# A change to a kernel

A Trainium2 kernel in Tile. Each change is traced through the code before it is run; then its result is given, and at the end why.

## The kernel

This version passes the check below. Parts that the changes do not touch are left out, as marked.

~~~python
from contextlib import ExitStack
import concourse.bass as bass
import concourse.tile as tile
from concourse import mybir
from concourse.bass import ds
from concourse.masks import make_identity
from concourse._compat import with_exitstack
F32 = mybir.dt.float32
I32 = mybir.dt.int32
BF16 = mybir.dt.bfloat16
FP16 = mybir.dt.float16
F32R = mybir.dt.float32r
AF = mybir.ActivationFunctionType
ALU = mybir.AluOpType
AX = mybir.AxisListType
ENG = mybir.EngineType
P = 128
D = 64
L = 3
T = 4
CH = T * P
BIG = 1.0e30
M_INIT = -1.0e20
NONE = 1.0e6
EPS = 1e-5
W = 32
BITS = 5
FAR = 2.0**100
GS = 4
LB = 4
FB = 4
BW = 6
BINS = 2 * LB
QUARTERS = P // W
PAIR = 2 * LB
NP = BINS * BW
GC = 16
ROWS = 8
STRIDE = W // 2
BACK = 8
PICKED = (1, 2, 2)
LEAD = 4
def slot(j):
    return j % 2 * (LB // 2) + j // 2
# ... lines 45 to 64 left out
):
    nc = tc.nc
    N = out.shape[0]
    NB = x.shape[0] // P
    NC = dst.shape[0]
    GS = 4
    groups = [(g, min(GS, NB - g)) for g in range(0, NB, GS)]
    J = -(-NC * NB // P)
    const = ctx.enter_context(tc.tile_pool(name="const", bufs=1))
    dram = ctx.enter_context(tc.tile_pool(name="dram", bufs=1, space=bass.MemoryType.DRAM))
    state = ctx.enter_context(tc.tile_pool(name="state", bufs=1))
    psum = ctx.enter_context(tc.tile_pool(name="psum", bufs=2, space=bass.MemoryType.PSUM))
    def ps(tag):
        return psum.tile([P, 512], F32, tag=tag, name=f"ps_{tag}")
    ident = const.tile([P, P], F32, name="ident")
    make_identity(nc, ident)
    wcat = const.tile([D, L, 3 * D], F32, name="wcat")
    bcat = const.tile([P, L, 3 * D], F32, name="bcat")
# ... lines 83 to 86 left out
    wq = const.tile([D, L, D], F32, name="wq")
    nc.sync.dma_start(wq, Wq.rearrange("l i o -> i l o"))
    bqT = const.tile([D, L], F32, name="bqT")
    with nc.allow_non_contiguous_dma(reason="three columns"):
        nc.scalar.dma_start(bqT, bq.rearrange("l o -> o l"))
    we = const.tile([D, L, D], F32, name="we")
    nc.sync.dma_start(we, We.rearrange("l i o -> i l o"))
    ev = const.tile([P, L, D], F32, name="ev")
    nc.sync.dma_start(ev[D:P], We.rearrange("l i o -> i l o"))
    eq = const.tile([D, L, P], F32, name="eq")
# ... lines 97 to 102 left out
    gb = const.tile([P, L - 1, 2, D], F32, name="gb")
    nc.scalar.dma_start(gb[:, :, 0, :], gamma.partition_broadcast(P))
    nc.scalar.dma_start(gb[:, :, 1, :], beta.partition_broadcast(P))
    eps = const.tile([P, 1], F32, name="eps")
    nc.vector.memset(eps, EPS)
    src_sb = const.tile([P, NC * T], I32, name="src_sb")
    nc.scalar.dma_start(src_sb, src)
    y = state.tile([P, NB, D], F32, name="y")
    nc.sync.dma_start(y, x.rearrange("(b p) d -> p b d", p=P))
    sk = state.tile([P, NB, D], F32, name="sk")
    qq = state.tile([P, NB * P], F32, name="qq")
    acc = state.tile([P, NB * P], F32, name="acc")
    meta = state.tile([P, NB, 3], F32, name="meta")
    pairs = dram.tile([P * J, 2], I32, name="pairs")
    n_pairs = const.tile([1, 1], I32, name="n_pairs")
    with tc.tile_pool(name="plan", bufs=1) as plan:
        NK = -(-NC // P)
        rows = plan.tile([P, NK, CH], I32, name="rows")
        first = plan.tile([P, NK], F32, name="first")
        last = plan.tile([P, NK], F32, name="last")
# ... lines 123 to 130 left out
        base = plan.tile([P, NB], F32, name="base")
        nc.gpsimd.iota(base, pattern=[[P, NB]], base=0, channel_multiplier=0, allow_small_or_imprecise_dtypes=True)
        chunk = plan.tile([P, NK], F32, name="chunk")
        nc.gpsimd.iota(chunk, pattern=[[P, NK]], base=0, channel_multiplier=1, allow_small_or_imprecise_dtypes=True)
        c_lo = plan.tile([P, NK], F32, name="c_lo")
        nc.vector.tensor_scalar(c_lo, chunk, -NONE, None, ALU.add)
        c_hi = plan.tile([P, NK], F32, name="c_hi")
        nc.vector.tensor_scalar(c_hi, chunk, 1.0, None, ALU.add)
        p_lo, p_hi = ps("a"), ps("s")
        for k in range(NK):
            has = plan.tile([P, NB], F32, tag="has", bufs=2, name="has")
            nc.vector.tensor_scalar(has, base, first[:, k : k + 1], None, ALU.is_gt)
            nc.vector.scalar_tensor_tensor(has, base, last[:, k : k + 1], has, ALU.is_le, ALU.mult)
            for col, p in ((c_lo, p_lo), (c_hi, p_hi)):
                m = plan.tile([P, NB], F32, tag="m", bufs=4, name="m")
                nc.vector.tensor_scalar(m, has, col[:, k : k + 1], None, ALU.mult)
                nc.tensor.transpose(p[:NB, k * P : (k + 1) * P], m, ident)
        span = plan.tile([NB, 3], F32, name="span")
# ... lines 149 to 153 left out
        ones = plan.tile([NB, P], F32, name="ones")
        nc.vector.memset(ones, 1.0)
        spread = plan.tile([NB, 2, P], F32, name="spread")
        nc.vector.tensor_scalar(spread[:, 0, :], ones, span[:, 0:1], None, ALU.mult)
        nc.vector.tensor_scalar(spread[:, 1, :], ones, span[:, 2:3], None, ALU.mult)
        upto = plan.tile([NB, NB], F32, name="upto")
# ... lines 160 to 166 left out
        end = plan.tile([P, NB], F32, name="end")
        nc.vector.tensor_copy(end, p_end[:, :NB])
        shift = plan.tile([P, NB], F32, name="shift")
        nc.vector.tensor_copy(shift, p_first[:, :NB])
        step = plan.tile([P, NB], F32, name="step")
# ... lines 172 to 174 left out
        pair = plan.tile([P, J], F32, name="pair")
        nc.gpsimd.iota(pair, pattern=[[1, J]], base=0, channel_multiplier=J, allow_small_or_imprecise_dtypes=True)
        of_b = plan.tile([P, J], F32, name="of_b")
        nc.vector.memset(of_b, 0.0)
        of_c = plan.tile([P, J], F32, name="of_c")
        nc.vector.tensor_scalar(of_c, pair, shift[:, 0:1], None, ALU.add)
        for b in range(NB - 1):
            past = plan.tile([P, J], F32, tag="past", bufs=2, name="past")
# ... lines 183 to 185 left out
        both = plan.tile([P, J, 2], I32, name="both")
# ... lines 187 to 199 left out
    def norm(pool, t, i):
        stat = pool.tile([P, NB], F32, tag="stat", name="stat", bufs=2)
        sq = pool.tile([P, NB, D], F32, tag="sq", name="sq", bufs=1)
# ... lines 203 to 206 left out
        var = pool.tile([P, NB], F32, tag="stat", name="var", bufs=2)
# ... lines 208 to 214 left out
    for layer in range(L):
        table = dram.tile([NB * P, 2 * D], F32, name=f"table{layer}")
        with tc.tile_pool(name=f"node{layer}", bufs=2) as work:
            for g, n in groups:
# ... lines 219 to 221 left out
                xT = work.tile([D, GS * P], F32, name="xT")
# ... lines 223 to 225 left out
                qT = work.tile([D, GS * P], F32, name="qT")
# ... lines 227 to 230 left out
                kv = work.tile([P, GS, 2 * D], F32, name="kv")
# ... lines 232 to 249 left out
        with tc.tile_pool(name=f"ahead{layer}", bufs=1) as ahead, tc.tile_pool(name=f"edge{layer}", bufs=2) as work:
            def load(pipe, iv):
                c = nc.values_load(
                    pairs[ds(iv, 1), 1:2],
                    engines=(ENG.SP, ENG.Pool),
                    min_val=0,
                    max_val=NC - 1,
                    skip_runtime_bounds_check_because="pairs of a block run from its first chunk to its last",
                )
                feat = pipe.intermediate_tile([P, T, 3 * D], F32, name="feat")
                to = pipe.intermediate_tile([P, CH], I32, name="to")
                idx = pipe.intermediate_tile([P, T], I32, name="idx")
                nc.gpsimd.tensor_copy(idx, src_sb[:, ds(c * T, T)])
                for t in range(T):
                    nc.gpsimd.indirect_dma_start(
                        out=feat[:, t, : 2 * D],
                        out_offset=None,
                        in_=table[:, :],
                        in_offset=bass.IndirectOffsetOnAxis(ap=idx[:, t : t + 1], axis=0),
                    )
                nc.sync.dma_start(to, dst[ds(c, 1), :].to_broadcast([P, CH]))
                nc.sync.dma_start(feat[:, :, 2 * D :], ea[ds(c, 1)].rearrange("o (t p) d -> p (o t) d", p=P))
                return feat, to, idx
            def attend(pipe, iv, loaded):
# ... lines 274 to 281 left out
                cur = work.tile([P, 3], F32, name="cur", bufs=3)
                nc.vector.tensor_copy(cur, meta[:, ds(b, 1), :])
                q = work.tile([P, P], F32, name="q", bufs=3)
# ... lines 285 to 288 left out
                featT = work.tile([P, CH], F32, name="featT")
# ... lines 290 to 292 left out
                score = work.tile([P, CH], F32, name="score")
                nc.vector.tensor_scalar(score, to, cur[:, 0:1], -BIG, ALU.not_equal, ALU.mult)
                new = work.tile([P, 2], F32, name="new", bufs=3)
# ... lines 296 to 305 left out
                neg = work.tile([P, 1], F32, name="neg", bufs=3)
                nc.vector.tensor_scalar(neg, new[:, 0:1], -1.0, None, ALU.mult)
                keep = work.tile([P, 1], F32, name="keep", bufs=3)
                nc.scalar.activation(keep, cur[:, 1:2], AF.Exp, bias=neg)
                total_p = work.tile([P, 1], F32, name="total_p", bufs=3)
                prob = work.tile([P, CH], F32, name="prob")
# ... lines 312 to 315 left out
                probT = work.tile([P, CH], F32, name="probT")
# ... lines 317 to 329 left out
        with tc.tile_pool(name=f"post{layer}", bufs=2) as work:
            inv = work.tile([P, NB], F32, name="inv", bufs=1)
            nc.vector.tensor_scalar(inv, meta[:, :, 2], 1.0e-30, None, ALU.max)
            nc.vector.reciprocal(inv, inv)
            for g, n in groups:
                w = work.tile([P, GS, P], F32, name="w")
# ... lines 336 to 344 left out
                wT = work.tile([P, GS * P], F32, name="wT")
# ... lines 346 to 360 left out
    with tc.tile_pool(name="end", bufs=1) as work:
        x0 = work.tile([P, NB, D], F32, name="x0")
        nc.sync.dma_start(x0, x.rearrange("(b p) d -> p b d", p=P))
        top = work.tile([P, NB], F32, name="top")
        nc.vector.tensor_reduce(top, y, AX.X, ALU.max)
        nc.vector.tensor_tensor(y, y, top.unsqueeze(2).to_broadcast([P, NB, D]), ALU.subtract)
        ex = work.tile([P, NB, D], F32, name="ex")
        nc.scalar.activation(ex, y, AF.Exp)
        lse = work.tile([P, NB], F32, name="lse")
# ... lines 370 to 399 left out
):
    nc = tc.nc
    N = out.shape[0]
    NB = x.shape[0] // P
    NC = dst.shape[0]
    NK = -(-NC // P)
    R = P + 2
# ... lines 407 to 420 left out
    const = ctx.enter_context(tc.tile_pool(name="const", bufs=1))
    dram = ctx.enter_context(tc.tile_pool(name="dram", bufs=1, space=bass.MemoryType.DRAM))
    state = ctx.enter_context(tc.tile_pool(name="state", bufs=1))
    psum = ctx.enter_context(tc.tile_pool(name="psum", bufs=2, space=bass.MemoryType.PSUM))
    inputs = ctx.enter_context(tc.tile_pool(name="inputs", bufs=1))
    picks = ctx.enter_context(tc.tile_pool(name="picks", bufs=3))
    feats = ctx.enter_context(tc.tile_pool(name="feats", bufs=FB))
    turns = ctx.enter_context(tc.tile_pool(name="turns", bufs=1))
    ahead = ctx.enter_context(tc.tile_pool(name="ahead", bufs=3))
    work = ctx.enter_context(tc.tile_pool(name="work", bufs=2))
    small = ctx.enter_context(tc.tile_pool(name="small", bufs=3))
    gates = ctx.enter_context(tc.tile_pool(name="gates", bufs=4 * LB))
    nodes = ctx.enter_context(tc.tile_pool(name="nodes", bufs=2))
    first_layer = ctx.enter_context(ExitStack())
    sorts = first_layer.enter_context(tc.tile_pool(name="sorts", bufs=2))
    def ps(tag):
        return psum.tile([P, 512], F32, tag=tag, name=f"ps_{tag}", bufs={"a": 2, "x": 2}.get(tag, 1))
    NT = NC // LB
    U0 = LEAD
    assert NP < NB and NT % 2 == 0 and U0 % 2 == 0
    EARLY = PICKED[0] * QUARTERS * BW
    rows_now = inputs.tile([P, NB, D], F32, name="rows_now")
    halves = {0: inputs.tile([P, EARLY, 2, D], F32R, name="halves")}
    start = turns.tile([P, NK * CH], F32, name="start")
    def placed(layer, k):
        return k < NT and (layer > 0 or k >= U0)
    def picked(layer, k):
        return PICKED[layer] if placed(layer, k) else 0
    eaS = dram.tile([NC, D, CH], F32, name="eaS")
    eaP = dram.tile([NT, P, LB * T * D], F32, name="eaP")
    toS = dram.tile([NT, P, CH], BF16, name="toS")
    keyS = dram.tile([NT // 2, 2 * QUARTERS, 2, LB, W], FP16, name="keyS")
    xts = [x] + [dram.tile([NB * P, D], F32, name=f"x{i}") for i in range(1, L)]
    HEAD = U0 * LB * T
    src_a = const.tile([P, HEAD], I32, name="src_a")
    nc.sync.dma_start(src_a, src[:, :HEAD])
    src_b = const.tile([P, NC * T], I32, name="src_b")
    loaded = {}
    def fetch(layer, k):
        c0, m = batches[k]
        feat = feats.tile([P, LB * T * 2 * D], F32, name="feat")
# ... lines 462 to 473 left out
    def gather(layer, k, c, index, i):
        feat = loaded[layer, k]
        for t in range(picked(layer, k), T):
            nc.gpsimd.indirect_dma_start(
                out=feat[:, c, t, 0],
                out_offset=None,
                in_=xts[layer][:, :],
                in_offset=bass.IndirectOffsetOnAxis(ap=index[:, i + t : i + t + 1], axis=0),
            )
    def indices(layer, k, c):
        c0, _ = batches[k]
        if not layer and k < U0:
            return src_a, (c0 + c) * T
        return src_b, (c0 + c) * T
    def gather_all(layer, k):
        for c in range(batches[k][1]):
            gather(layer, k, c, *indices(layer, k, c))
    pending = []
    def await_turn(layer, k):
        pending.extend((layer, k, c) for c in range(batches[k][1]))
    def release(layer, upto, copy=nc.vector.tensor_copy):
        while pending and pending[0][0] == layer and pending[0][1] * LB + pending[0][2] < upto:
            layer, k, c = pending.pop(0)
            index, i = indices(layer, k, c)
            gate = gates.tile([P, T], I32, name="gate")
            copy(gate, index[:, i : i + T])
            gather(layer, k, c, gate, 0)
    ident = const.tile([P, P], F32, name="ident")
    make_identity(nc, ident)
    count = const.tile([P, 1], F32, name="count")
    nc.gpsimd.iota(count, pattern=[[0, 1]], base=0, channel_multiplier=1, allow_small_or_imprecise_dtypes=True)
    spot = const.tile([P, T], F32, name="spot")
    nc.gpsimd.iota(spot, pattern=[[P, T]], base=2 * P + 1, channel_multiplier=1, allow_small_or_imprecise_dtypes=True)
    ruler = const.tile([P, CH], FP16, name="ruler")
    nc.gpsimd.iota(ruler, pattern=[[1, CH]], base=0, channel_multiplier=0, allow_small_or_imprecise_dtypes=True)
    rank = const.tile([P, BW], F32, name="rank")
    nc.gpsimd.iota(rank, pattern=[[P, BW]], base=0, channel_multiplier=1, allow_small_or_imprecise_dtypes=True)
    edges = const.tile([P, BINS + 1], F32, name="edges")
# ... lines 512 to 526 left out
    bqT = const.tile([D, L], F32, name="bqT")
    bkT = const.tile([D, L], F32, name="bkT")
# ... lines 529 to 531 left out
    ws = const.tile([D, L, D + 1], F32, name="ws")
    nc.scalar.dma_start(ws[:, :, :D], Ws.rearrange("l i o -> i l o"))
    sb = const.tile([P, L, D + 1], F32, name="sb")
    nc.scalar.dma_start(sb[:, :, :D], bs.partition_broadcast(P))
    def enter(g, n):
        y = rows_now[:, g : g + n]
        nc.sync.dma_start(y, x[g * P : (g + n) * P, :].rearrange("(j p) d -> p j d", p=P))
        return y
    def rows_of(g, n):
        y = nodes.tile([P, GS, D], F32, name="xr")[:, :n]
        nc.sync.dma_start(y, x[g * P : (g + n) * P, :].rearrange("(j p) d -> p j d", p=P))
        return y
# ... lines 544 to 548 left out
    spans = dram.tile([NK * P, 2], F32, name="spans")
    places = dram.tile([NC, BITS + 1, CH], BF16, name="places")
    base = const.tile([1, len(batches)], I32, name="base")
    spare_row = nodes.tile([P, 2, GS, R], F32, name="both", bufs=1).rearrange("p h j c -> p (h j c)")
    assert 5 * NC <= 4 * GS * R and NC <= GS * P
    ends = spare_row[0:1, : 2 * NC].rearrange("o (c two) -> o c two", two=2)
    span = const.tile([P, NK, 2], F32, name="span")
    low = const.tile([P, NK + 1], F32, name="low")
    tables = [dram.tile([(NB + 1) * P + BACK, R], F32, name=f"part{h}") for h in range(2)]
    empty = const.tile([P, R], F32, name="empty")
    qq = dram.tile([P, (NB + 1) * P + BACK], F32, name="qq")
    sk = state.tile([P, NB, D + 1], F32, name="sk")
    eps = const.tile([P, 1], F32, name="eps")
    def locate(k, m):
        half = CH // 2
        for i in range(2):
            at = slice(k * CH + i * half, k * CH + (i + 1) * half)
            room = nodes.tile([P, 2, GS, P], F32, name="w", bufs=1).rearrange("p h j c -> p (h j c)")
# ... lines 567 to 577 left out
    own = const.tile([P, 1], F32, name="own")
    nc.vector.tensor_copy(own, count)
    bit = const.tile([P, BITS + 1], F32, name="bit")
# ... lines 581 to 587 left out
    code = const.tile([P, LB * (BITS + 1)], F32, name="code")
# ... lines 589 to 596 left out
    codeT = const.tile([P, P], BF16, name="codeT")
    nc.vector.memset(codeT, 0.0)
    nc.vector.tensor_scalar(codeT[: LB * (BITS + 1)], pc[: LB * (BITS + 1), :P], FAR, None, ALU.mult)
    tos = [const.tile([P, CH], BF16, name=f"to{i}") for i in range(2)]
    for to in tos:
# ... lines 602 to 617 left out
    fours = sorts.tile([P, 2 * T * D], F32, name="eN", bufs=1)
# ... lines 619 to 627 left out
    def mask_out(k):
        n = min(P, NC - k * P)
        nc.vector.tensor_scalar(
            start[:n, k * CH : (k + 1) * CH], rows[k][:n], float(N), low[:n, k : k + 1], ALU.min, ALU.subtract
        )
    eq = const.tile([D, L, P], F32, name="eq")
    be = const.tile([P, L], F32, name="be")
    def widen(i):
# ... lines 636 to 638 left out
        room = sorts.tile([P, 2 * T * D], F32, name="eN", bufs=1)
# ... lines 640 to 657 left out
    def judge():
        for _ in range(3):
            yield
        first, last = ends[:, :, 0], ends[:, :, 1]
        odd = nodes.tile([P, GS * P], F32, name="wT", bufs=1)[0:1].bitcast(BF16)[:, : 2 * NC]
        odd = odd.rearrange("o (k c) -> o k c", k=2)
# ... lines 664 to 693 left out
    ve = const.tile([P, L, D], F32, name="ve")
    bvb = const.tile([P, L, D], F32, name="bvb")
    gb = const.tile([P, L - 1, 2, D], F32, name="gb")
    ROW_ONE, ROW_P, ROW_H, ROW_B = BITS, BITS + 1, BITS + 2, BITS + 3
    assert NT * LB <= NC and U0 >= 1
    NG = -(-NT * LB // GC)
    few = const.tile([P, NG], F32, name="few")
    fewest = const.tile([1, NG], F32, name="fewest")
    worst = const.tile([1, 1], F32, name="worst")
    tri = const.tile([P, P], BF16, name="tri")
    ones = const.tile([P, P], BF16, name="ones")
    keyc = const.tile([P, LB], BF16, name="keyc")
    pickc = const.tile([P, LB], BF16, name="pickc")
    twice = const.tile([P, D], F32R, name="twice")
    kept = {0: const.tile([P, PAIR, QUARTERS, W], F32R, name="kept0")}
    stamps = [const.tile([P, LB * T, W], BF16, name=f"stamp{i}") for i in range(2)]
    def tools():
        nc.vector.memset(ones, 1.0)
        nc.vector.tensor_scalar(tri, ruler[:, :P], count, None, ALU.is_ge)
        nc.vector.tensor_tensor(twice, ident[:, :D], ident[:, D:], ALU.add)
        at = [ident[:, i::W] for i in range(ROW_B + 1)]
        nc.vector.scalar_tensor_tensor(keyc, at[ROW_H], float(P), at[ROW_P], ALU.mult, ALU.add)
        nc.vector.scalar_tensor_tensor(pickc, at[ROW_B], float(P), at[ROW_P], ALU.mult, ALU.add)
        for stamp in stamps:
            nc.vector.memset(stamp, 0.0)
            nc.vector.memset(stamp[:, :, ROW_ONE], 1.0)
    marks = {}
    def mark(g):
# ... lines 722 to 724 left out
        S = src_b[:, c0 * T : (c0 + m) * T]
        misc = sorts.tile([P, ROWS, GC * T], BF16, name="misc")[:, :, : m * T]
        pos = sorts.tile([P, GC * T], F32, name="pos")[:, : m * T]
        spare = sorts.tile([P, 5, GC * T], F32, name="spare", bufs=1)[:, :, : m * T]
        ge = sorts.tile([P, BINS + 1, GC * T], FP16, name="ge", bufs=1)[:, :, : m * T]
        lh = ge[:, :BINS]
        by = "p (c t) -> p c t"
# ... lines 732 to 748 left out
        counts = sorts.tile([P, BINS * GC * T], FP16, name="counts", bufs=1)[:, : BINS * n]
# ... lines 750 to 781 left out
        pn = ps("a")
# ... lines 783 to 803 left out
    class Move:
        def __init__(self, k, n):
            self.k, self.c0 = k, k * LB
            self.raw, self.rest, self.eT = [None, None], [None, None], [None, None]
            self.stamp = stamps[n % 2]
            self.hits = {}
        def load(self, i):
            self.raw[i] = sorts.tile([P, 2 * T * D], F32, name="raw", bufs=4)
            nc.sync.dma_start(
                self.raw[i].rearrange("p (c d) -> p c d", d=D),
                ea[self.c0 + 2 * i : self.c0 + 2 * i + 2].rearrange("c (t p) d -> p (c t) d", p=P),
            )
        def part(self, i, n):
            words = self.rest[i] if n else self.raw[i]
            return words.bitcast(BF16).rearrange("p (e two) -> p e two", two=2)[:, :, 0 if n == 2 else 1]
        def prepare(self, t, i):
            if t == 1:
                self.rest[i] = sorts.tile([P, 2 * T * D], F32, name="rest", bufs=4)
                nc.vector.tensor_tensor(self.rest[i], self.raw[i], self.part(i, 0), ALU.subtract)
                if not i:
                    misc, self.pos = marks[self.c0 // GC]
                    self.at = (self.c0 % GC) * T
                    spots = slice(self.at, self.at + LB * T)
                    nc.vector.tensor_copy(self.stamp[:, :, :BITS], misc[:, :BITS, spots].rearrange("p r c -> p c r"))
                    nc.vector.tensor_copy(
                        self.stamp[:, :, ROW_P : ROW_B + 1], misc[:, BITS:, spots].rearrange("p r c -> p c r")
                    )
            elif t == 2:
                nc.vector.tensor_tensor(self.part(i, 2), self.rest[i], self.part(i, 1), ALU.subtract)
        def row(self, t, i):
            for c in range(2 * i, 2 * i + 2):
                hit = sorts.tile([P, CH], BF16, name="hit", bufs=16)
                at = self.at + c * T + t
                nc.vector.tensor_scalar(hit, ruler, self.pos[:, at : at + 1], None, ALU.is_equal)
                self.hits[t, c] = hit
        def products(self, ts):
            if not ts[0]:
                self.px = [ps("x") for _ in range(2)]
                self.pm = ps("m")
            for t in ts:
                for i in range(2):
                    for part in range(3):
                        for j in range(2):
                            nc.tensor.matmul(
                                self.px[i][j * D : (j + 1) * D, :],
                                self.part(i, part)[:, (j * T + t) * D : (j * T + t + 1) * D],
                                self.hits[t, 2 * i + j],
                                start=(t == 0 and part == 0),
                                stop=(t == T - 1 and part == 2),
                            )
            for t in ts:
                for c in range(LB):
                    nc.tensor.matmul(
                        self.pm[c * W : (c + 1) * W, :],
                        self.stamp[:, c * T + t, :],
                        self.hits[t, c],
                        start=(t == 0),
                        stop=(t == T - 1),
                    )
        def drain(self):
            self.to = sorts.tile([P, CH], BF16, name="to", bufs=1)
            nc.scalar.copy(self.to, self.pm)
            for i in range(2):
                self.eT[i] = sorts.tile([P, CH], F32, name="eT")
                nc.scalar.copy(self.eT[i], self.px[i])
            nc.scalar.dma_start(toS[self.k], self.to)
            for i in range(2):
                c = self.c0 + 2 * i
                nc.scalar.dma_start(eaS[c : c + 2].rearrange("c d e -> (c d) e"), self.eT[i])
        def across(self, i):
            pn = ps("ma"[i])
            for t in range(T):
                nc.tensor.transpose(pn[:, t * P : (t + 1) * P], self.eT[i][:, t * P : (t + 1) * P], ident)
            eN = sorts.tile([P, 2 * T * D], F32, name="eN", bufs=1)
            nc.scalar.copy(
                eN.rearrange("p (j t d) -> p t j d", j=2, d=D), pn.rearrange("p (t j d) -> p t j d", j=2, d=D)
            )
            nc.scalar.dma_start(eaP[self.k, :, 2 * i * T * D : 2 * (i + 1) * T * D], eN)
        def index(self):
            k = self.k
            pa = ps("a")
            pi = pa[:, : T * LB].rearrange("p (t c) -> p t c", t=T)
            pk = pa[:LB, 2 * P :]
            nc.tensor.matmul(pk, keyc, self.to[:, : 2 * P], start=True, stop=True)
            for t in range(T):
                nc.tensor.matmul(pi[:, t], self.to[:, t * P : (t + 1) * P], pickc, start=True, stop=True)
            nc.vector.tensor_scalar(
                src_b[:, k * LB * T : (k + 1) * LB * T].rearrange("p (c t) -> p t c", t=T),
                pi,
                float(N - 1),
                None,
                ALU.min,
            )
            key = small.tile([LB, 2 * QUARTERS, W], FP16, name="key", bufs=1)
            nc.scalar.copy(key.rearrange("c q e -> c (q e)"), pk)
            nc.scalar.dma_start(keyS[k // 2, :, k % 2].rearrange("q c e -> c q e"), key)
            coded.add(k)
    def sorter():
# ... lines 902 to 904 left out
        for move in moves:
            g = move.c0 // GC
            if not marked or marked[-1][0] != g:
                marked.append((g, move))
        halves = [(t, i) for t in range(T) for i in range(2)]
        for i in range(2):
# ... lines 911 to 920 left out
        yield
        marking = iter(())
        prior = None
        for n, move in enumerate(moves):
            after = moves[n + 1] if n + 1 < len(moves) else None
            if not n or moves[n - 1].c0 // GC != move.c0 // GC:
                for _ in marking:
                    pass
                marking = mark(marked.pop(0)[0]) if marked else iter(())
                at = 0
            if prior:
                prior.index()
                prior.across(0)
            if at == 8:
                next(marking, None)
            at += 1
            yield
            for half in halves[4:]:
                move.row(*half)
            move.products((0, 1))
            next(marking, None)
            at += 1
            yield
# ... lines 944 to 946 left out
            if after:
                for half in halves[:4]:
                    after.prepare(*half)
            next(marking, None)
            at += 1
            yield
# ... lines 953 to 955 left out
            move.products((2, 3))
            if after:
                for t, i in halves[4:6]:
                    after.prepare(t, i)
                    if n + 2 < len(moves):
                        moves[n + 2].load(i)
            move.drain()
            next(marking, None)
            at += 1
            yield
            prior = move
        prior.index()
        for i in range(2):
# ... lines 969 to 972 left out
        last = small.tile([1, 1], F32, name="least")
# ... lines 974 to 978 left out
    def split(layer, g, n):
        y = rows_now[:, g : g + n]
        those = halves[g >= EARLY][:, g - EARLY * (g >= EARLY) :][:, :n]
        nc.scalar.copy(those[:, :, 0], y)
        nc.vector.tensor_tensor(those[:, :, 1], y, those[:, :, 0], ALU.subtract)
        for b in range(g, g + n):
            halved[b] = layer
    def opening():
        those = [(g, n) for g, n in groups if g < EARLY]
        for g, n in those:
            if g not in entered:
                entered[g] = enter(g, n)
        yield
        for g, n in those:
            split(0, g, n)
            yield
    def halve(layer, most):
        for g, n in groups:
            if most and halved.get(g, 0) < layer < L and (layer - 1, g) in written:
                split(layer, g, n)
                most -= 1
    class Picker:
        def __init__(self, layer):
            self.layer = layer
            ts = range(PICKED[layer])
            self.loads = [(k, t) for k in range(U0 if not layer else 0, NT, 2) for t in ts]
            self.aims = [(k, t, i) for k, t in self.loads for i in range(QUARTERS // 2)]
            self.banks = list(self.aims)
            self.keys, self.hots = {}, {}
            self.turn = 0
        def load(self):
            while self.loads and len(self.keys) < 2:
                k, t = self.loads[0]
                if not self.layer and not {k, k + 1} <= coded:
                    return
                key = picks.tile([P, PAIR * P], FP16, name="key", bufs=2)
                nc.sync.dma_start(
                    key,
                    keyS[k // 2, t * QUARTERS : (t + 1) * QUARTERS].rearrange("q k c e -> (q k c e)").partition_broadcast(P),
                )
                self.keys[k, t] = key
                self.loads.pop(0)
        def aim(self):
            self.load()
            if not self.aims or self.aims[0][:2] not in self.keys or self.hots:
                return
            k, t, i = self.aims.pop(0)
            made = []
            for h in range(BW):
                hot = picks.tile([P, 2 * PAIR * W], F32R, name="hot", bufs=BW)
                nc.vector.tensor_scalar(
                    hot,
                    self.keys[k, t][:, 2 * i * PAIR * W : 2 * (i + 1) * PAIR * W],
                    rank[:, h : h + 1],
                    None,
                    ALU.is_equal,
                )
                made.append(hot)
            self.hots[k, t, i] = made
            if i == QUARTERS // 2 - 1:
                del self.keys[k, t]
            self.load()
        def bank(self, tag="x"):
            if not self.banks:
                return
            self.aim()
            k, t, i = self.banks.pop(0)
            made = self.hots.pop((k, t, i))
            px = ps(tag)
            for q in range(2):
                for h in range(BW):
                    b = (t * QUARTERS + 2 * i + q) * BW + h
                    assert halved[b] == self.layer
                    cols = slice(q * PAIR * W, (q + 1) * PAIR * W)
                    nc.tensor.matmul(
                        px[:, cols],
                        halves[b >= EARLY][:, b - EARLY * (b >= EARLY)].rearrange("p h d -> p (h d)"),
                        made[h][:, cols],
                        start=(h == 0),
                        stop=(h == BW - 1),
                    )
            nc.scalar.copy(
                kept[t][:, :, 2 * i : 2 * i + 2].rearrange("p c q e -> p q c e"),
                px.rearrange("p (q c e) -> p q c e", q=2, e=W),
            )
            if self.layer:
                self.aim()
        def natural(self, k, t, c, out):
            those = kept[t][:, k % 2 * LB + c].rearrange("p q e -> p (q e)")
            nc.tensor.matmul(out, those, twice, start=True, stop=True)
        def naturals(self, k, tags):
            if not picked(self.layer, k):
                return
            n = PICKED[self.layer]
            if n == 1:
                pn = ps(tags[0]).rearrange("p (k c d) -> p k c d", k=2, d=D)
            for j in range(2):
                if n > 1:
                    pn = ps(tags[j]).rearrange("p (t c d) -> p t c d", t=n, d=D)
                for t in range(n):
                    for c in range(LB):
                        self.natural(k + j, t, c, pn[:, t if n > 1 else j, c])
                found = loaded[self.layer, k + j]
                if n > 1:
                    nc.vector.tensor_copy(found[:, :, :n, 0].rearrange("p c t d -> p t c d"), pn)
                else:
                    nc.vector.tensor_copy(found[:, :, 0, 0], pn[:, j])
    def late():
        for g, n in groups + [(NB, 1)]:
# ... lines 1088 to 1105 left out
    def project(layer, g, n, y):
# ... lines 1107 to 1109 left out
        xT = nodes.tile([D, GS * P], F32, name="xT", bufs=1)
# ... lines 1111 to 1114 left out
        qs = nodes.tile([P, GS * P], F32, name="qs", bufs=1)
# ... lines 1116 to 1124 left out
    def begin(g, n):
        y = entered.get(g)
        if y is None:
            y = entered[g] = enter(g, n)
            yield
        yield from project(0, g, n, y)
    def norm(t, n, i, more=False):
        stat = small.tile([P, GS, nc.vector.BN_STATS_DIM], F32, name="stat")
        mv = small.tile([P, GS, nc.vector.BN_AGGR_DIM], F32, name="mv")
# ... lines 1134 to 1137 left out
        dev = small.tile([P, GS], F32, name="dev")[:, :n]
# ... lines 1139 to 1150 left out
    def finish(layer, g, n):
        at_end = g + n == NB
        both = nodes.tile([P, 2, GS, R], F32, name="both", bufs=1)
# ... lines 1154 to 1163 left out
        mm = small.tile([P, 2, GS], F32, name="mm")[:, :, :n]
        qb = sk[:, g : g + n, D].unsqueeze(1).to_broadcast([P, 2, n])
        nc.vector.tensor_tensor(mm, qb, both[:, :, :n, P], ALU.subtract)
        top = small.tile([P, GS], F32, name="top")[:, :n]
# ... lines 1168 to 1173 left out
        w = nodes.tile([P, 2, GS, P], F32, name="w", bufs=1)
# ... lines 1175 to 1182 left out
        wT = nodes.tile([P, GS * P], F32, name="wT", bufs=1)
        nc.scalar.copy(wT[:, : n * P], pt[:, : n * P])
        el = small.tile([P, 2, GS], F32, name="el")[:, :, :n]
        nc.vector.tensor_tensor(el, mm, both[:, :, :n, P + 1], ALU.mult)
        inv = small.tile([P, GS], F32, name="inv")
        has = small.tile([P, GS], F32, name="has")[:, :n]
# ... lines 1189 to 1192 left out
        vb = nodes.tile([P, GS, D], F32, name="vb", bufs=1)[:, :n]
# ... lines 1194 to 1219 left out
        top = small.tile([P, GS], F32, name="high")[:, :n]
        nc.vector.tensor_reduce(top, y, AX.X, ALU.max)
        nc.vector.tensor_tensor(y, y, top.unsqueeze(2).to_broadcast([P, n, D]), ALU.subtract)
        ex = nodes.tile([P, GS, D], F32, name="ex", bufs=1)[:, :n]
# ... lines 1224 to 1228 left out
        lse = small.tile([P, GS], F32, name="lse")
# ... lines 1230 to 1245 left out
    def advance(those=None):
        those = active if those is None else those
        for g in list(those):
            if next(g, those) is those:
                those.remove(g)
    class Unit:
        def __init__(self, layer, c, m):
            self.layer, self.c, self.m = layer, c, m
            self.rows = P if m > 1 else W
            self.q = ahead.tile([P, (LB - 1) * STRIDE + W], F32, name="q")
# ... lines 1256 to 1265 left out
        def ask(self):
            k = self.c // LB
            b = nc.values_load(
                base[0:1, k : k + 1],
                engines=(ENG.SP,),
                min_val=0,
                max_val=NB * P,
                skip_runtime_bounds_check_because="the least of a batch's nodes, NB*128 at most",
            )
            self.b = b + STRIDE * (self.c % LB)
            n = (self.m - 1) * STRIDE + W
            nc.sync.dma_start(self.q[:, :n], qq[:, ds(self.b, n)])
        def feat(self, j):
            c = self.c + j
            return loaded[self.layer, c // LB][:, c % LB]
        def across(self):
            self.featT = work.tile([P, LB, CH], F32, name="featT")
            if not self.plain:
                self.turned(True)
        def turned(self, back):
            kept = eaS[self.c : self.c + self.m].rearrange("c d e -> d c e")
            here = self.featT[D:, : self.m, :]
            if back:
                nc.sync.dma_start(here, kept)
            else:
                nc.sync.dma_start(kept, here)
        def turn(self, i):
            js = range(2 * i, min(2 * i + 2, self.m))
            if self.plain:
                for j in js:
                    pt = ps("a")
                    for t in range(T):
                        nc.tensor.transpose(
                            pt[:, t * P : (t + 1) * P], self.feat(j)[:, t].rearrange("p h d -> p (h d)"), ident
                        )
                    nc.scalar.copy(self.featT[:, j, :], pt)
                return
            n = len(js)
            pt = ps("a")[:, : n * CH // 2].rearrange("p (j t e) -> p j t e", j=n, e=P)
            for j in js:
                rows = self.feat(j)[:, :, 0].rearrange("p t d -> p (t d)")
                for t in range(0, T, 2):
                    nc.tensor.transpose(pt[:, j - js[0], t // 2], rows[:, t * D : (t + 2) * D], ident)
            featT = self.featT[:D, js[0] : js[0] + n, :].rearrange("d j (t h e) -> d j t h e", h=2, e=P)
            for h in range(2):
                nc.scalar.copy(featT[:, :, :, h, :], pt[h * D : (h + 1) * D])
        def scores(self, bank):
            n = self.rows
            self.p_s = ps(bank)
            quarters = [slice(slot(j) * W, (slot(j) + 1) * W) for j in range(n // W)]
            for j, rows in enumerate(quarters):
                nc.tensor.matmul(self.p_s[rows], codeT[:, rows], self.to, start=True, stop=(j >= self.m))
            for j, rows in enumerate(quarters[: self.m]):
                nc.tensor.matmul(
                    self.p_s[rows], self.q[:, j * STRIDE : j * STRIDE + W], self.featT[:, j, :], start=False, stop=True
                )
            if self.plain and self.k >= NT:
                self.turned(False)
            self.part = work.tile([P, R], F32, name="part", bufs=4)
            top = small.tile([P, 1], F32, name="most")
            nc.vector.tensor_reduce(top[:n], self.p_s[:n], AX.X, ALU.max)
            neg = self.part[:n, P : P + 1]
            nc.vector.tensor_scalar(neg, top[:n], -1.0, -M_INIT, ALU.mult, ALU.min)
            self.prob = work.tile([P, CH], F32, name="prob", bufs=1)
            nc.scalar.activation(
                self.prob[:n], self.p_s[:n], AF.Exp, bias=neg, accum_out=self.part[:n, P + 1 : P + 2]
            )
        def weights(self):
            n = self.rows
            p_t = ps("p").rearrange("p (t n) -> p t n", t=T)
            for t in range(T):
                nc.tensor.transpose(p_t[:, t, :n], self.prob[:n, t * P : (t + 1) * P], ident[:n, :n])
            self.probT = work.tile([P, T, P], F32, name="probT", bufs=1)
            copy = nc.vector.tensor_copy if self.layer else nc.scalar.copy
            copy(self.probT[:, :, :n], p_t[:, :, :n])
        def sums(self):
            p_g = ps("g")[:, :P]
            c = self.c % LB
            batch = loaded[self.layer, self.c // LB]
            quarters = [slice(slot(j) * W, (slot(j) + 1) * W) for j in range(self.m)]
            for t in range(T):
                for j, rows in enumerate(quarters):
                    nc.tensor.matmul(
                        p_g[rows, :].rearrange("n (h d) -> n h d", h=2),
                        self.probT[:, t, rows],
                        batch[:, c + j, t],
                        start=(t == 0),
                        stop=(t == T - 1),
                    )
            for rows in [slice(0, P)] if self.m == LB else quarters:
                nc.scalar.copy(self.part[rows, :P], p_g[rows, :])
        def store(self):
            for h in range(min(2, self.m)):
                n = (self.m - h + 1) // 2 * W
                at = slot(h) * W
                nc.sync.dma_start(
                    tables[(self.c + h) % 2][ds(self.b + STRIDE * h, n), :], self.part[at : at + n, :]
                )
    widen(0)
    first = begin(*groups[0])
    next(first)
    mask_out(0)
    rest = locate(0, U0 * LB)
    next(rest)
    release(0, LB + 1)
    next(first, None)
    next(rest)
    release(0, LB + 2)
    for _ in first:
        pass
    for _ in rest:
        pass
    release(0, LB + 3)
    nc.vector.tensor_copy(base, ends[:, ::LB, 0])
# ... lines 1380 to 1386 left out
    waiting = [begin(g, n) for g, n in groups[2:]]
    chunks = {}
    NU = len(units)
    CLOSE = NU - 5
    def ask(layer, u):
        if u < NU:
            chunks[layer, u] = Unit(layer, *units[u])
            chunks[layer, u].ask()
    rooms = [(0, k) for k in range(2, FB)]
    def serve():
        while rooms:
            layer, k = rooms[0]
            if k < len(batches):
                if not layer and placed(0, k) and k not in moved:
                    return
                fetch(layer, k)
                await_turn(layer, k)
            elif layer + 1 < L and k - len(batches) < FB:
                if not layer and k - len(batches) not in moved:
                    return
                fetch(layer + 1, k - len(batches))
            rooms.pop(0)
    def room(layer, k):
        rooms.append((layer, k))
        serve()
    def move(n):
        for _ in range(n):
            next(sorting, None)
            serve()
    class Line:
        def __init__(self, layer):
            self.layer = layer
            self.todo = list(zip(done, groups))
            self.scored = self.weighed = self.summed = self.stored = 0
        def sums(self, to):
            for u in range(self.summed, to):
                chunks[self.layer, u].sums()
                if units[u][1] == LB or u == NU - 1:
                    room(self.layer, u + FB if units[u][1] == LB else len(batches) - 1 + FB)
                self.summed = u + 1
        def weights(self, to):
            for u in range(self.weighed, to):
                chunks[self.layer, u].weights()
                self.weighed = u + 1
        def scores(self, to, bank="s"):
            for u in range(self.scored, to):
                chunks[self.layer, u].scores(bank)
                self.scored = u + 1
        def store(self):
            for u in range(self.stored, self.summed):
                chunks[self.layer, u].store()
                self.stored = u + 1
            ended = sum(units[self.stored - 1]) if self.stored else 0
            while self.todo and self.todo[0][0] <= ended:
                ending.append(finish(self.layer, *self.todo.pop(0)[1]))
    def step(n=1):
        for _ in range(n):
            advance()
    def close_up(n=1):
        step(n)
        for _ in range(n):
            advance(ending)
    ask(0, 0)
    chunks[0, 0].across()
    serve()
    for layer in range(L):
        line = Line(layer)
        def free(u, j):
            lead = 2 * LB if not layer else min(2 * LB, LB + u)
            release(layer, u * LB + j + 1 + lead, nc.scalar.copy)
        if not layer:
            picker = Picker(layer)
        for u in range(NU - 3):
            close = u >= CLOSE
            this = chunks[layer, u]
            paces = (0,) * 4 if layer else ((6, 4, 2, 2), (2,) * 4)[u] if u < 2 else (1,) * 4
            odd = u % 2 and (layer or u + 1 >= U0)
            line.store()
            if waiting:
                active.append(waiting.pop(0))
# ... lines 1467 to 1469 left out
            free(u, 1)
            close_up(3) if close else step()
            move(paces[0])
            move(paces[1])
            line.scores(u)
            if layer:
                picker.bank()
            elif odd:
                picker.bank("g")
            ask(layer, u + 1)
            chunks[layer, u + 1].across()
            close_up() if close else step()
            this.turn(1)
            free(u, 2)
            free(u, 3)
            line.weights(u)
            close_up(3) if close else step()
            move(paces[2])
            if odd:
                picker.naturals(u + 1, "ms" if layer else "s")
            if layer:
                picker.bank()
            elif not odd and u + 2 >= U0:
                picker.bank("s")
            picker.load()
            move(paces[3])
            line.sums(u)
            picker.aim()
        more = layer + 1 < L
        for _ in sorting:
            pass
        serve()
        if not layer:
            first_layer.close()
            later = ctx.enter_context(tc.tile_pool(name="later", bufs=1))
            halves[1] = later.tile([P, NB - EARLY, 2, D], F32R, name="halves1")
            kept[1] = later.tile([P, PAIR, QUARTERS, W], F32R, name="kept1")
        assert not picker.banks
        if more:
            picker = Picker(layer + 1)
            picker.aim()
        u = NU - 3
        line.sums(u - 1)
        line.weights(u - 1)
        line.scores(u)
        ask(layer, u + 1)
        chunks[layer, u + 1].across()
        full, rest = chunks[layer, u], chunks[layer, u + 1]
        line.store()
        full.turn(0)
        free(u, 0)
# ... lines 1521 to 1580 left out
def kernel_body(tc: tile.TileContext, *args):
    nc = tc.nc
    with tc.tile_pool(name="flag", bufs=1) as pool:
        irregular = pool.tile([1, 1], I32, name="irregular")
        with tc.manual_schedule(engines={ENG.PE, ENG.DVE, ENG.Activation, ENG.SP, ENG.Pool}):
            main_path(tc, *args, irregular)
        flag = nc.values_load(irregular[0:1, 0:1], min_val=0, max_val=1, skip_runtime_bounds_check_because="a comparison")
        with tc.If(flag > 0):
            general_path(tc, *args)
_W = ["Wq", "bq", "Wk", "bk", "Wv", "bv", "We", "Ws", "bs", "ln_gamma", "ln_beta"]
def kernel(**inputs):
# ... lines 1592 to 1595 left out
    N, E = x.shape[0], src.shape[0]
    NP, NC = -(-N // P) * P, -(-E // CH)
    EP = NC * CH
# ... lines 1599 to 1610 left out
    args = [nc.dram_tensor(n, a.shape, mybir.dt.from_np(a.dtype), kind="ExternalInput").ap() for n, a in arrays.items()]
    args.append(nc.dram_tensor("out_0", (N, D), F32, kind="ExternalOutput").ap())
# ... lines 1613 to 1617 left out
~~~

## The check

Each version is built for the chip and then run in the instruction-level simulator with its race detector on. The run must end, and the outputs must be finite and agree with the reference within bounds. A version can fail by a data race, a semaphore race, a deadlock, NaN or inf, wrong values, a read of memory that it has not written, or a refusal by the build. The simulator fills memory that was never written with NaN and refuses most reads of bytes that still belong to an earlier tile. Tile gives a tile its slot at its first write; tiles of one tag take their slots in the order in which the code first writes them, while other ready work may be reordered; a deadlock over slots is found when the kernel is built.

## Change 1, to the kernel above

~~~diff
--- before.py
+++ after.py
@@ -871,7 +871,7 @@
                 c = self.c0 + 2 * i
                 nc.scalar.dma_start(eaS[c : c + 2].rearrange("c d e -> (c d) e"), self.eT[i])
         def across(self, i):
-            pn = ps("ma"[i])
+            pn = ps("pa"[i])
             for t in range(T):
                 nc.tensor.transpose(pn[:, t * P : (t + 1) * P], self.eT[i][:, t * P : (t + 1) * P], ident)
             eN = sorts.tile([P, 2 * T * D], F32, name="eN", bufs=1)
@@ -928,18 +928,20 @@
                     pass
                 marking = mark(marked.pop(0)[0]) if marked else iter(())
                 at = 0
+            move.products((0,))
             if prior:
                 prior.index()
                 prior.across(0)
             if at == 8:
                 next(marking, None)
             at += 1
-            yield
             for half in halves[4:]:
                 move.row(*half)
-            move.products((0, 1))
+            move.products((1,))
             next(marking, None)
             at += 1
+            yield
+            move.products((2,))
             yield
             if prior:
                 prior.across(1)
@@ -953,7 +955,7 @@
             if after:
                 for half in halves[:4]:
                     after.row(*half)
-            move.products((2, 3))
+            move.products((3,))
             if after:
                 for t, i in halves[4:6]:
                     after.prepare(t, i)
@@ -1020,12 +1022,13 @@
                 self.loads.pop(0)
         def aim(self):
             self.load()
-            if not self.aims or self.aims[0][:2] not in self.keys or self.hots:
+            if not self.aims or self.aims[0][:2] not in self.keys or len(self.hots) > (self.layer > 0):
                 return
             k, t, i = self.aims.pop(0)
             made = []
+            pool = later if self.layer and i % 2 else picks
             for h in range(BW):
-                hot = picks.tile([P, 2 * PAIR * W], F32R, name="hot", bufs=BW)
+                hot = pool.tile([P, 2 * PAIR * W], F32R, name="hot", bufs=BW)
                 nc.vector.tensor_scalar(
                     hot,
                     self.keys[k, t][:, 2 * i * PAIR * W : 2 * (i + 1) * PAIR * W],
@@ -1039,6 +1042,9 @@
                 del self.keys[k, t]
             self.load()
         def bank(self, tag="x"):
+            for _ in self.steps(tag):
+                pass
+        def steps(self, tag="x"):
             if not self.banks:
                 return
             self.aim()
@@ -1057,12 +1063,15 @@
                         start=(h == 0),
                         stop=(h == BW - 1),
                     )
+                    if h % 3 == 2:
+                        yield
             nc.scalar.copy(
                 kept[t][:, :, 2 * i : 2 * i + 2].rearrange("p c q e -> p q c e"),
                 px.rearrange("p (q c e) -> p q c e", q=2, e=W),
             )
             if self.layer:
                 self.aim()
+            yield
         def natural(self, k, t, c, out):
             those = kept[t][:, k % 2 * LB + c].rearrange("p q e -> p (q e)")
             nc.tensor.matmul(out, those, twice, start=True, stop=True)
@@ -1339,6 +1348,9 @@
             copy = nc.vector.tensor_copy if self.layer else nc.scalar.copy
             copy(self.probT[:, :, :n], p_t[:, :, :n])
         def sums(self):
+            for _ in self.adding():
+                pass
+        def adding(self):
             p_g = ps("g")[:, :P]
             c = self.c % LB
             batch = loaded[self.layer, self.c // LB]
@@ -1352,6 +1364,7 @@
                         start=(t == 0),
                         stop=(t == T - 1),
                     )
+                yield
             for rows in [slice(0, P)] if self.m == LB else quarters:
                 nc.scalar.copy(self.part[rows, :P], p_g[rows, :])
         def store(self):
@@ -1418,9 +1431,10 @@
             self.layer = layer
             self.todo = list(zip(done, groups))
             self.scored = self.weighed = self.summed = self.stored = 0
-        def sums(self, to):
+        def sums(self, to, between=iter(())):
             for u in range(self.summed, to):
-                chunks[self.layer, u].sums()
+                for _ in chunks[self.layer, u].adding():
+                    next(between, None)
                 if units[u][1] == LB or u == NU - 1:
                     room(self.layer, u + FB if units[u][1] == LB else len(batches) - 1 + FB)
                 self.summed = u + 1
@@ -1470,30 +1484,36 @@
             free(u, 1)
             close_up(3) if close else step()
             move(paces[0])
-            move(paces[1])
+            move(paces[1] if u < 2 else 0)
+            first = picker.steps("x" if layer else "g") if layer or odd else iter(())
+            if layer:
+                next(first, None)
+                next(first, None)
             line.scores(u)
-            if layer:
-                picker.bank()
-            elif odd:
-                picker.bank("g")
+            for _ in first:
+                pass
             ask(layer, u + 1)
             chunks[layer, u + 1].across()
             close_up() if close else step()
             this.turn(1)
             free(u, 2)
             free(u, 3)
+            second = picker.steps() if layer else iter(())
+            next(second, None)
+            move(0 if u < 2 else 1)
             line.weights(u)
             close_up(3) if close else step()
             move(paces[2])
             if odd:
                 picker.naturals(u + 1, "ms" if layer else "s")
-            if layer:
-                picker.bank()
-            elif not odd and u + 2 >= U0:
-                picker.bank("s")
+            next(second, None)
             picker.load()
             move(paces[3])
-            line.sums(u)
+            if not layer and not odd and u + 2 >= U0:
+                picker.bank("s")
+            line.sums(u, second)
+            for _ in second:
+                pass
             picker.aim()
         more = layer + 1 < L
         for _ in sorting:
~~~

### Trace

**Step 1. The hunks in order.**
1. `across`: `"ma"[i]` becomes `"pa"[i]`, so half 0 uses tag p instead of m.
2. `sorter`: `products((0,))` moves to the head of an iteration. Then come index, across(0), rows and `products((1,))`, a yield, `products((2,))`, a yield. Tags x and m, `hit` slots.
3. `sorter`: `products((2, 3))` becomes `products((3,))`.
4. `aim`: two entries in `hots` for layers above 0; odd `i` takes its `hot` tiles from pool `later`.
5. `bank` becomes a wrapper over the generator `steps`, which holds one PSUM tile over yields.
6. `sums` becomes a wrapper over `adding`, with a yield per `t`.
7. `Line.sums` gets `between`.
8. The unit loop: `first` and `second` interleave picker work; from u = 2 on the second sorter move goes after `turn(1)`; layer 0's even `bank("s")` goes after the last move.

**Step 2. PSUM tags.** `ps` gives a and x two banks, and m, s, p and g one each: 2+2+4 = 8 banks, all that the Trainium skill's PSUM page gives a partition. No tag is new; p was already used by `weights`. Main path code is under `manual_schedule` for all five engines, so the question is whether a request ever precedes in code the release of its slot.

**Step 3. Does across(0) meet a held p?** `weights` takes p, transposes, and copies to `probT` inside one call. `across` takes p, transposes four times, and `nc.scalar.copy` drains it with no yield. The old tag m would now be held by `move.pm`, since `products((0,))` has just taken it; p is free there. No cycle by this tag.

**Step 4. x and m over an iteration.** `if not ts[0]` is true for (0,), false for (1,), (2,), (3,), so px and pm are allocated once. `start=(t == 0 and part == 0)` and `stop=(t == T - 1 and part == 2)` still fall on the first and last matmul. At iteration n the preceding `drain` has copied both px and pm, so both x slots and m have their releases issued. They are now held at yields 1, 2 and 3, before at 2 and 3. Layer 0's visible users between yields take s (`scores`, `naturals`, `bank("s")`), g (`steps("g")`, `adding`), a (`turn`) and p. Tags of `project` and `finish` are left out; the old version already held both x and m over yields.

**Step 5. Are operands ready for products t=0 at the head?** For n ≥ 1 the previous iteration made `after.prepare` over `halves[:4]` (t=1 makes `rest` and the stamp), `after.row` over `halves[:4]` (hits for t=0,1), and `prepare` for `halves[4:6]` (t=2 writes part 2). All precede the yield. For n=0 the old first segment had no row or prepare for this move, and the second made only `halves[4:]` before `products((0, 1))`. The t=0 hits and part 2 therefore had to exist before the loop, in left-out lines. Rows for t=2,3 are written in segment 1, before `products((2,))`. Reads are of written data.

**Step 6. `hit` slots.** There are 16; a move uses 4·4. While move n still owes `products((3,))`, `after.row` takes 8 slots, those of move n's t=0,1 hits. Both products were issued in segment 1. The next 8, at the head of iteration n+1, replace t=2,3, issued by then. For `raw` (4), `moves[n + 2].load` stands after `products((3,))`; for `rest` (4), move n+1 takes the slots of n−1. `to` (1) and `eT` (2) are overwritten at drain, after prior's index and both across calls. No slot waits forwards.

**Step 7. Yield count and picker lead.** The printed segments number four before and after. For u=0,1 the moves stay 6,4,2,2 and 2,2,2,2: 22. For later u, one of the four moves merely shifts. Layer 0's first bank is at u=2 (`u + 2 >= U0`) and needs 4 and 5 in `coded`. Index of move 1 is in iteration 2's first segment, about yield 9 plus the prologue, against 26 moves. At u=4, pair 6,7 needs about 17 plus the prologue, against over 30. The rate is one sort move per unit, so a middle trip keeps the lead. `hots.pop` finds its key.

**Step 8. Extra `move(1)` in later layers.** `sorting` is exhausted by `for _ in sorting`; `next(sorting, None)` returns None, and `serve` finds only rooms already released by `room`. Nothing is consumed twice.

**Step 9. The two sets of hot tiles.** Layers 1 and 2: say `hots` = {A(i=0), B(i=1)}. `first` starts: `len(self.hots) > 1` blocks aim, A is popped, six matmuls run over two nexts, `scores`, then the rest. The final `aim` writes C (i=0) into the six `picks` slots of A, after all A matmuls are issued. `second` pops B from `later`; its final aim writes D into B's six slots after its last matmul. Between pop and end no other aim runs; `picker.load` only loads keys. With `len(self.keys) < 2` and two key buffers, a key is dropped after its i=1 aim. If only one set is ready, the aim at the head takes the other pool. No overwriting tile is requested before its readers.

**Step 10. Is `later` bound?** Layer 0 short-circuits on `self.layer`. `later = ctx.enter_context(...)` runs before `Picker(layer + 1)` and its `aim()`. The closure sees it.

**Step 11. `kept` and naturals.** At odd u, `first` runs out before `naturals`, so the last half of the pair is in `kept`. Then `second` has issued only q=0, h=0..2 into PSUM. The yields are q0h2, q0h5, q1h2, q1h5, copy. Nexts: one before weights, one after naturals, four in `adding`; the copy falls at t=2, after the naturals that read the old `kept`. The old reader precedes the new writer in code, and Tile orders them.

**Step 12. Accumulation over interleaving.** In px, q=0 finishes before q=1's start clears the bank's bits; the Trainium skill's PSUM page says bits are cleared, not data. Other matmuls in between write g, s, m, p or a, hence other banks. Sums stay right.

**Step 13. x held in later layers.** `second` holds one x bank over `weights`, `step`, `naturals` ("ms") and `sums` ("g"). `first` has drained by then, and one x bank stays free. A left-out generator would have to hold two x at once to block; nothing printed does.

**Step 14. `adding` and `room`.** The for loop runs the generator to its end, so `part` is copied before `room` and `fetch`. In layer 0 `second` is an empty iterator; the shared default is too. All names exist.

**Step 15. Space.** `hot` is 2·8·32·4 = 2048 bytes; six more are 12288 bytes in `later`, which opens after `sorts` closes. Printed `sorts` tiles: hit 16384, raw 8192, rest 8192, eT 4096, eN 2048, misc 2048, spare 1280, ge 1152, to 1024, counts 1024, pos 512, about 45.9 KB. `later` holds 4096 + 12288 + 512·(NB−24). That stays below the room of `sorts` up to NB of about 81. NB is not printed, so the full sum cannot be formed. `hot` keeps dtype F32R and VectorE as writer, legal as SBUF output.

**Step 16. Weighing.** No certain fault was met. The riskiest new access is the set of `later` hot tiles together with the open px. The reuse is closed by the `self.aim()` after the last matmul in `steps`, and the `kept` overwrite by its place behind `naturals`. What remains is space and the unseen tags in `finish` and `project`. The forecast is that the version passes.

Verdict before the run: it passes the check (chance of passing: 77 in 100).

### Result

The version passed the check. It also gave the right result on a Trainium2 chip.

## Why change 1 passed

A near version deadlocked:

~~~text
DeadlockException: Deadlock detected!
Tile ps_m_926 (needed by I-927, InstMatmult from kernel.py::876) is waiting for a slot of tag 'm' of pool 'psum' (bufs=1); all of that tag's slots are held by ps_m_899.
Tile raw_1038 (needed by I-1039, InstDMACopy from kernel.py::812) is waiting for a slot of tag 'raw' (without tag= or offset=, a tile's tag is its name) of pool 'sorts' (bufs=4); all of that tag's slots are held by raw_624, raw_626, raw_819, raw_822.
[cut]
~~~

From that version to this one:

~~~diff
--- before.py
+++ after.py
@@ -872,5 +872,5 @@
                 nc.scalar.dma_start(eaS[c : c + 2].rearrange("c d e -> (c d) e"), self.eT[i])
         def across(self, i):
-            pn = ps("ma"[i])
+            pn = ps("pa"[i])
             for t in range(T):
                 nc.tensor.transpose(pn[:, t * P : (t + 1) * P], self.eT[i][:, t * P : (t + 1) * P], ident)
~~~

The place most easily broken is the PSUM tag of `across(0)`. The new order runs `move.products((0,))` first, and `if not ts[0]` takes `self.pm = ps("m")` there. That bank is freed only when `drain` copies it with `nc.scalar.copy(self.to, self.pm)`, after `move.products((3,))`, three yields later. Tag m has one buffer in `ps`. `prior.across(0)` follows in the same segment, so it must not ask for m. `pn = ps("pa"[i])` gives it p, which `weights` takes and copies out within one call, and which `across` drains without a yield.

The near version differs in that line alone and keeps `"ma"[i]`. Its message says ps_m_926, needed by matmul I-927 at the transpose of `across`, waits for tag m, held by ps_m_899. That is likely the pm of the current move. The transpose stands on the PE queue before the products that must come before the drain, so the slot is never freed. The wait of raw_1038 is likely a consequence.

The old kernel kept m safe by calling `prior.across(0)` before `move.products((0, 1))`. The deciding rule comes from the code (one m buffer, hand-ordered engines) and from the message: on a hand-ordered engine a slot must not be requested ahead of work on that same engine that must come before its release.

The trace in hindsight. Step 3 decided it: it saw that m "would now be held by `move.pm`" and that p is free at that point, which is the near version's deadlock exactly. The recounts agree: 8 banks, 22 moves in the first two units, 16 `hit` slots, 45,952 bytes of printed `sorts` tiles, and the copy of `second` at t=2. Step 16 named the `later` hot tiles as the riskiest access, while the near run points to tag m. Step 5 for n=0, step 7's prologue, step 11's claim about which half is in `kept`, and steps 4, 13 and 15 leaned on left-out lines. The pass settles these for the tested input, space and unseen tags included.

To carry over. When a product is moved ahead of another user of a single-buffered PSUM tag in a hand-ordered schedule, list which tags stay held until the drain and check that every request between takes a different one.
